# A change to a kernel

A Trainium2 kernel in Tile for eight cores. Each change is traced through the code before it is run; then its result is given, and at the end why.

## The inputs

From the reference program:

~~~python
kernel_name = 'mk_macaron_d1_jaxref_r4_a3cb0b'
~~~

The reference program's inputs, by name, type and shape, before any split over the cores:

~~~text
L0_attn_x: bfloat16 [2, 2048, 256]
L0_attn_Wq: bfloat16 [256, 256]
L0_attn_bq: bfloat16 [256]
L0_attn_Wk: bfloat16 [256, 1024]
L0_attn_bk: bfloat16 [1024]
L0_attn_Wv: bfloat16 [256, 1024]
L0_attn_bv: bfloat16 [1024]
L0_attn_Wo: bfloat16 [1024, 256]
L0_attn_bo: bfloat16 [256]
L0_attn_Wc: bfloat16 [16, 64]
L0_ffn_W_r: bfloat16 [256, 256]
L0_ffn_W_k: bfloat16 [256, 256]
L0_ffn_W_v: bfloat16 [256, 256]
L0_ffn_mu_r: bfloat16 [256]
L0_ffn_mu_k: bfloat16 [256]
~~~

## The kernel

This version passes the check below.

~~~python
import numpy as np
from concourse import bass, mybir
bf16 = mybir.dt.bfloat16
f32 = mybir.dt.float32
AF = mybir.ActivationFunctionType
OP = mybir.AluOpType
ALL = ("core_a", "core_b", "hbm")
G8 = [list(range(8))]
EPS = 1e-5
def input_shard_spec():
    return {
        "L0_attn_x": ("core_a", None, None),
        "L0_attn_Wq": (None, ALL),
        "L0_attn_bq": (ALL,),
        "L0_attn_Wk": (None, ALL),
        "L0_attn_bk": (ALL,),
        "L0_attn_Wv": (None, ALL),
    }
def _select_table():
    t = np.zeros((8, 32, 8), np.float32)
    for c in range(8):
        b, r = divmod(c, 4)
        for i in range(4):
            k = 4 * i + r - 1
            if k >= 0:
                t[c, k, i] = 1.0
                t[c, 8 * (k // 4) + 4 * b + k % 4, 4 + i] = 1.0
    return t
def kernel(tc, ins, outs):
    nc = tc.nc
    x = ins["L0_attn_x"]
    W = {k: ins["L0_ffn_W_" + k] for k in "rkv"}
    table = nc.inline_tensor(_select_table(), name="halo_select")
    from contextlib import ExitStack
    with ExitStack() as es:
        cst = es.enter_context(tc.sbuf_pool(name="cst", bufs=1))
        sm = es.enter_context(tc.sbuf_pool(name="sm", bufs=8))
        wk = es.enter_context(tc.sbuf_pool(name="wk", bufs=4))
        pp = es.enter_context(tc.sbuf_pool(name="pp", bufs=4))
        ps_s = es.enter_context(tc.psum_pool(name="ps_s", bufs=2))
        ps_a = es.enter_context(tc.psum_pool(name="ps_a", bufs=1))
        ps_o = es.enter_context(tc.psum_pool(name="ps_o", bufs=2))
        es.enter_context(tc.manual_schedule())
        def const(shape, dt, name):
            return cst.tile(shape, dt, name=name)
        wld = {k: const([128, 2, 256], bf16, "wld_" + k) for k in "rkv"}
        xb = const([128, 4, 256], bf16, "xb")
        xh = const([16, 256], bf16, "xh")
        sel32 = const([32, 8], f32, "sel32")
        mu = const([128, 2, 2], bf16, "mu")
        wq = const([128, 2, 32], bf16, "wq")
        wc = const([32, 128], bf16, "wc")
        bq = const([32, 1], bf16, "bq")
        bk = const([128, 1], bf16, "bk")
        wkk = const([128, 2, 128], bf16, "wkk")
        wv = const([128, 2, 128], bf16, "wv")
        wo = const([128, 8, 256], bf16, "wo")
        bv = const([128, 8], bf16, "bv")
        bo = const([128, 256], bf16, "bo")
        xa = [const([128, 8, 256], bf16, f"xa{i}") for i in range(4)]
        yr = [const([128, 8, 128], bf16, f"yr{i}") for i in range(4)]
        og = [const([128, 8, 256], bf16, f"og{i}") for i in range(4)]
        hal = const([32, 256], bf16, "hal")
        V = [[const([128, 4, 2, 65], bf16, f"v{b}{i}") for i in range(4)] for b in range(2)]
        ident = const([128, 128], bf16, "ident")
        mhalf = const([128, 4], f32, "mhalf")
        dummy = const([128, 1], f32, "dummy")
        nc.vector.memset(ident[:], 1.0)
        nc.vector.memset(mhalf[:], -0.5)
        pid = nc.sync.partition_id()
        rr = nc.sync.snap(pid % 4) if hasattr(nc.sync, "snap") else pid % 4
        xv = x[0].rearrange("(i q p) f -> q p i f", i=4, q=4, p=128)
        nc.sync.dma_start(out=xb[:, 0, :], in_=xv[bass.ds(rr, 1), :, 0, :].rearrange("o p f -> (o p) f"))
        nc.scalar.dma_start(out=xh[:], in_=x[0].rearrange("(k p) f -> k p f", p=128)[:, 127, :])
        nc.scalar.dma_start(out=wld["k"][:], in_=W["k"].rearrange("(a p) c -> p a c", p=128))
        nc.gpsimd.dma_start(out=mu[:, 0, :], in_=ins["L0_ffn_mu_r"].rearrange("(a p) -> p a", p=128))
        nc.gpsimd.dma_start(out=mu[:, 1, :], in_=ins["L0_ffn_mu_k"].rearrange("(a p) -> p a", p=128))
        nc.scalar.dma_start(out=wld["r"][:], in_=W["r"].rearrange("(a p) c -> p a c", p=128))
        nc.sync.dma_start(out=sel32[:], in_=table[bass.ds(pid, 1), :, :].rearrange("o p f -> (o p) f"))
        nc.sync.dma_start(out=xb[:, 1:4, :], in_=xv[bass.ds(rr, 1), :, 1:4, :].rearrange("o p i f -> (o p) i f"))
        nc.sync.dma_start(out=wld["v"][:], in_=W["v"].rearrange("(a p) c -> p a c", p=128))
        nc.gpsimd.affine_select(out=ident[:], in_=ident[:], pattern=[[-1, 128]], compare_op=OP.is_equal,
                                fill=0.0, base=0, channel_multiplier=1)
        nc.gpsimd.memset(wc[:], 0.0)
        nc.scalar.activation(dummy[:], mhalf[:, 0:1], AF.Exp)
        nc.sync.dma_start(out=wq[:], in_=ins["L0_attn_Wq"].rearrange("(a p) c -> p a c", p=128))
        nc.sync.dma_start(out=wc[0:16, 0:64], in_=ins["L0_attn_Wc"][:, :])
        nc.sync.dma_start(out=wc[16:32, 64:128], in_=ins["L0_attn_Wc"][:, :])
        nc.sync.dma_start(out=bq[:], in_=ins["L0_attn_bq"].rearrange("(p o) -> p o", o=1))
        nc.sync.dma_start(out=bk[:], in_=ins["L0_attn_bk"].rearrange("(p o) -> p o", o=1))
        nc.sync.dma_start(out=wkk[:], in_=ins["L0_attn_Wk"].rearrange("(a p) c -> p a c", p=128))
        nc.sync.dma_start(out=wv[:], in_=ins["L0_attn_Wv"].rearrange("(a p) c -> p a c", p=128))
        nc.sync.dma_start(out=wo[:], in_=ins["L0_attn_Wo"].rearrange("(a p) c -> p a c", p=128))
        nc.sync.dma_start(out=bv[:], in_=ins["L0_attn_bv"].rearrange("(a p) -> p a", p=128))
        nc.sync.dma_start(out=bo[:], in_=ins["L0_attn_bo"][:].partition_broadcast(128))
        cc = es.enter_context(tc.collective(
            replica_groups=G8, sems=16,
            shared_outs=[t[:] for t in xa + yr + og] + [hal[:]]))
        sems = list(cc.sems)
        def bcast(dst, src, **kw):
            s = sems.pop(0)
            inc = cc.remote_dma_broadcast_einops(dst, src, remote_sem=s, **kw)
            cc.wait_inc(s, inc, acquire=[dst])
        def ln_stats(src, n):
            st = sm.tile([n, 6], f32, name="st", tag="st")
            nc.vector.bn_stats(st[:], src)
            mv = sm.tile([n, 2], f32, name="mv", tag="mv")
            nc.vector.bn_aggr(mv[:], st[:])
            ve = sm.tile([n, 1], f32, name="ve", tag="ve")
            nc.vector.tensor_scalar(ve[:], mv[:, 1:2], EPS, None, op0=OP.add)
            rs = sm.tile([n, 1], f32, name="rs", tag="rs")
            nc.gpsimd.tensor_tensor(rs[:], ve[:], mhalf[:n, 0:1], op=OP.pow)
            return mv, rs
        def ln_apply(src, dst, st):
            nc.vector.tensor_scalar(dst, src, st[0][:, 0:1], st[1][:], op0=OP.subtract, op1=OP.mult)
        def transposed(src, dst):
            pt = ps_o.tile([128, 2, 128], bf16, tag="o", name="ptx")
            for ct in range(2):
                nc.tensor.transpose(pt[:, ct, :], src[:, ct * 128:(ct + 1) * 128], ident[:])
            nc.vector.tensor_copy(dst, pt[:])
        wT = {}
        def ffn(xt, resid, out, halo=None):
            pk = ps_o.tile([128, 2, 128], f32, tag="o", name="pk")
            for s in range(2):
                if s == 1 and halo is not None:
                    halo()
                    yield 0.1
                for jt in range(2):
                    for ct in range(2):
                        nc.tensor.matmul(pk[:, jt, :], lhsT=wT["k"][s][:, ct, jt * 128:(jt + 1) * 128],
                                         rhs=xt[:, ct, 1 - s:129 - s], start=(s == 0 and jt == 0 and ct == 0),
                                         stop=(s == 1 and ct == 1), skip_group_check=True)
            rk = wk.tile([128, 2, 128], bf16, name="rk", tag="rk")
            nc.vector.tensor_scalar(rk[:], pk[:], 0.0, None, op0=OP.max)
            pr = ps_o.tile([128, 256], f32, tag="o", name="pr")
            n = 0
            for s in range(2):
                for ct in range(2):
                    nc.tensor.matmul(pr[:], lhsT=xt[:, ct, 1 - s:129 - s], rhs=wT["r"][s][:, ct, :],
                                     start=(n == 0), stop=(n == 3))
                    n += 1
            k2 = wk.tile([128, 2, 128], bf16, name="k2", tag="k2")
            nc.vector.tensor_tensor(k2[:], rk[:], rk[:], op=OP.mult)
            yield 1.0
            th = wk.tile([128, 256], f32, name="th", tag="th")
            nc.scalar.activation(th[:], pr[:], AF.Tanh, scale=0.5)
            pv = ps_o.tile([128, 256], f32, tag="o", name="pv")
            for jt in range(2):
                nc.tensor.matmul(pv[:], lhsT=k2[:, jt, :], rhs=wT["v"][:, jt, :], start=(jt == 0), stop=(jt == 1))
            u = wk.tile([128, 256], f32, name="u", tag="u")
            nc.vector.scalar_tensor_tensor(u[:], th[:], 1.0, pv[:], op0=OP.add, op1=OP.mult)
            nc.vector.tensor_tensor(out, u[:], resid, op=OP.add)
            yield 0.3
        xnh = const([16, 256], bf16, "xnh")
        xt1 = [const([128, 2, 129], bf16, f"xt1_{i}") for i in range(4)]
        x1 = [const([128, 256], f32, f"x1_{i}") for i in range(4)]
        phs = const([128, 2, 4], bf16, "phs")
        def stage1(i):
            st = ln_stats(xb[:, i, :], 128)
            yield 0
            xn = wk.tile([128, 256], bf16, name="xn", tag="xn")
            ln_apply(xb[:, i, :], xn[:], st)
            transposed(xn, xt1[i][:, :, 1:129])
            nc.gpsimd.tensor_copy(xt1[i][:, :, 0:1], phs[:, :, i:i + 1])
            yield 0.2
            yield from ffn(xt1[i], xb[:, i, :], x1[i][:])
            st = ln_stats(x1[i][:], 128)
            yield 0
            xn2 = wk.tile([128, 256], bf16, name="xn2", tag="xn")
            ln_apply(x1[i][:], xn2[:], st)
            xs = wk.tile([128, 2, 128], bf16, name="xs", tag="xs")
            transposed(xn2, xs[:])
            bcast(xa[i][:], xs[:].rearrange("p a t -> p (a t)"), repeat="R p f -> S p R f")
            yield 0.2
        sel = const([32, 8], bf16, "sel")
        muf = const([128, 2, 2], f32, "muf")
        omu = const([128, 2, 2], f32, "omu")
        def prep_weight(k):
            pt = ps_o.tile([128, 2, 256], bf16, tag="o", name="pt")
            for ct in range(2):
                for dt_ in range(2):
                    nc.tensor.transpose(pt[:, ct, dt_ * 128:(dt_ + 1) * 128],
                                        wld[k][:, dt_, ct * 128:(ct + 1) * 128], ident[:])
            if k == "v":
                wT["v"] = const([128, 2, 256], bf16, "wvT")
                nc.scalar.mul(wT["v"][:], pt[:], 0.25)
            else:
                m = 0 if k == "r" else 1
                a = const([128, 2, 256], bf16, f"w{k}T1")
                b_ = const([128, 2, 256], bf16, f"w{k}T2")
                nc.vector.tensor_tensor(a[:], pt[:], muf[:, m, :].unsqueeze(2).to_broadcast([128, 2, 256]), op=OP.mult)
                for ct in range(2):
                    nc.scalar.activation(b_[:, ct, :], pt[:, ct, :], AF.Copy, scale=omu[:, m, ct:ct + 1])
                wT[k] = (a, b_)
        sth = ln_stats(xh[:], 16)
        s1 = [stage1(i) for i in range(4)]
        ln_apply(xh[:], xnh[:], sth)
        nc.vector.tensor_copy(muf[:], mu[:])
        nc.vector.tensor_scalar(omu[:], mu[:], -1.0, 1.0, op0=OP.mult, op1=OP.add)
        prep_weight("k")
        next(s1[0])
        nc.vector.tensor_copy(sel[:], sel32[:])
        ph = ps_o.tile([128, 2, 4], f32, tag="o", name="ph")
        for ct in range(2):
            nc.tensor.matmul(ph[:, ct, :], lhsT=xnh[:, ct * 128:(ct + 1) * 128], rhs=sel[0:16, 0:4],
                             start=True, stop=True)
        nc.vector.tensor_copy(phs[:], ph[:])
        next(s1[0])
        prep_weight("r")
        next(s1[1])
        next(s1[0])
        prep_weight("v")
        next(s1[1])
        next(s1[0])
        next(s1[2])
        next(s1[0])
        wqT = const([32, 2, 128], bf16, "wqT")
        wqc = const([128, 2, 128], bf16, "wqc")
        bqc = const([128, 1], f32, "bqc")
        bkf = const([128, 1], f32, "bkf")
        bvb = const([128, 8, 128], bf16, "bvb")
        bias_o = const([128, 256], f32, "bias_o")
        x1b = [const([128, 256], f32, f"x1b_{i}") for i in range(4)]
        def prep_q():
            nc.vector.tensor_copy(bkf[:], bk[:])
            pq = ps_o.tile([32, 2, 128], bf16, tag="o", name="pq")
            for ct in range(2):
                nc.tensor.transpose(pq[:, ct, :], wq[:, ct, :], ident[:])
            nc.scalar.copy(wqT[:], pq[:])
            pw = ps_o.tile([128, 2, 128], f32, tag="o", name="pw")
            for ct in range(2):
                nc.tensor.matmul(pw[:, ct, :], lhsT=wqT[:, ct, :], rhs=wc[:], start=True, stop=True)
            nc.scalar.copy(wqc[:], pw[:])
            pb = ps_o.tile([128, 1], f32, tag="o", name="pb")
            nc.tensor.matmul(pb[:], lhsT=wc[:], rhs=bq[:], start=True, stop=True)
            nc.scalar.copy(bqc[:], pb[:])
        def prep_bias():
            nc.gpsimd.tensor_copy(bvb[:], bv[:].unsqueeze(2).to_broadcast([128, 8, 128]))
            yield 0
            pbo = ps_o.tile([128, 256], f32, tag="o", name="pbo")
            for kt in range(8):
                nc.tensor.matmul(pbo[:], lhsT=bvb[:, kt, :], rhs=wo[:, kt, :], start=(kt == 0), stop=(kt == 7))
            nc.vector.tensor_tensor(bias_o[:], pbo[:], bo[:], op=OP.add)
            for i in range(4):
                nc.gpsimd.tensor_tensor(x1b[i][:], x1[i][:], bias_o[:], op=OP.add)
            yield 1.0
        for i in range(4):
            for b in range(2):
                nc.gpsimd.memset(V[b][i][:, :, :, 64:65], 1.0)
        qT = [[const([128, 512], bf16, f"qT{b}{i}") for i in range(4)] for b in range(2)]
        kT = [[const([128, 512], bf16, f"kT{b}{i}") for i in range(4)] for b in range(2)]
        Y = [const([128, 8, 128], bf16, f"Y{i}") for i in range(4)]
        rec = const([128, 2, 8, 4], f32, "rec")
        def project(b, i):
            xv_ = xa[i][:].rearrange("p r (a t) -> p a r t", a=2)
            for w_, bias_, dst in ((wqc, bqc, qT[b][i]), (wkk, bkf, kT[b][i])):
                p_ = ps_o.tile([128, 512], f32, tag="o", name="pqk")
                for ct in range(2):
                    nc.tensor.matmul(p_[:], lhsT=w_[:, ct, :], rhs=xv_[:, ct, 4 * b:4 * b + 4, :],
                                     start=(ct == 0), stop=(ct == 1))
                if i == 0 and w_ is wkk:
                    nc.scalar.activation(dst[:], p_[:], AF.Identity, bias=bias_[:])
                else:
                    nc.vector.tensor_scalar(dst[:], p_[:], bias_[:], None, op0=OP.add)
                if i > 0:
                    yield 0.53
            p_ = ps_o.tile([128, 4, 128], f32, tag="o", name="pvv")
            for q in range(4):
                for ct in range(2):
                    nc.tensor.matmul(p_[:, q, :], lhsT=xv_[:, ct, 4 * b + q, :], rhs=wv[:, ct, :],
                                     start=(ct == 0), stop=(ct == 1))
            nc.vector.tensor_copy(V[b][i][:, :, :, 0:64], p_[:].rearrange("p q (h l) -> p q h l", h=2))
            yield 0.53
        def finalize(i):
            pt = ps_o.tile([128, 8, 128], bf16, tag="o", name="pty")
            for kt in range(8):
                nc.tensor.transpose(pt[:, kt, :], yr[i][:, kt, :], ident[:])
            yT = wk.tile([128, 8, 128], bf16, name="yT", tag="yT")
            nc.vector.tensor_copy(yT[:], pt[:])
            yield 0.6
            po = ps_o.tile([128, 256], f32, tag="o", name="po")
            for kt in range(8):
                nc.tensor.matmul(po[:], lhsT=yT[:, kt, :], rhs=wo[:, kt, :], start=(kt == 0), stop=(kt == 7))
            x2 = wk.tile([128, 256], f32, name="x2", tag="x2")
            nc.vector.tensor_tensor(x2[:], po[:], x1b[i][:], op=OP.add)
            st = ln_stats(x2[:], 128)
            yield 1.05
            yield 0
            xn3 = wk.tile([128, 256], bf16, name="xn3", tag="xn3")
            ln_apply(x2[:], xn3[:], st)
            bcast(hal[8 * i:8 * i + 8, :], xn3[127:128, :], repeat="R p f -> S (R p) f")
            xt = wk.tile([128, 2, 129], bf16, name="xt3", tag="xt3")
            transposed(xn3, xt[:, :, 1:129])
            yield 0.2
            yield 0
            def halo():
                ph = ps_o.tile([128, 2, 1], f32, tag="o", name="ph3")
                n = 8 * (i + 1)
                for ct in range(2):
                    nc.tensor.matmul(ph[:, ct, :], lhsT=hal[0:n, ct * 128:(ct + 1) * 128],
                                     rhs=sel[0:n, 4 + i:5 + i], start=True, stop=True)
                nc.vector.tensor_copy(xt[:, :, 0:1], ph[:])
            ob = wk.tile([128, 256], bf16, name="ob", tag="ob")
            yield from ffn(xt, x2[:], ob[:], halo=halo)
            bcast(og[i][:], ob[:], repeat="R p f -> S p R f")
            for b in range(2):
                nc.sync.dma_start(out=outs[0][b, 512 * i:512 * i + 512, :].rearrange("(r p) f -> p r f", p=128),
                                  in_=og[i][:, 4 * b:4 * b + 4, :])
            yield 0
        steps = [(b, g, p) for g in range(8) for b in range(2) for p in range(g + 1)]
        S_t, P_t, acc_t = {}, {}, {}
        def qk(t):
            b, g, p = steps[t]
            S = S_t[t] = ps_s.tile([128, 2, 512], f32, tag="S", name="S")
            for kt in range(2):
                d = 128 if (p == g and kt == 1) else 0
                ki, kq = divmod(2 * p + kt, 4)
                for h in range(2):
                    hs = slice(64 * h, 64 * h + 64)
                    nc.tensor.matmul(S[:, h, 256 * kt:256 * kt + 256 - d],
                                     lhsT=kT[b][ki][hs, kq * 128:(kq + 1) * 128],
                                     rhs=qT[b][g // 2][hs, 256 * (g % 2) + d:256 * (g % 2) + 256],
                                     start=True, stop=True)
        def softexp(t):
            b, g, p = steps[t]
            S = S_t.pop(t)
            P = P_t[t] = pp.tile([128, 2, 512], bf16, tag="P", name="P")
            n = 384 if p == g else 512
            nc.scalar.activation(P[:, :, 0:n], S[:, :, 0:n], AF.Exp, scale=0.125)
            if p == g:
                for kt in range(2):
                    nc.gpsimd.affine_select(out=P[:, :, 256 * kt:256 * kt + 128], in_=P[:, :, 256 * kt:256 * kt + 128],
                                            pattern=[[0, 2], [1, 128]], compare_op=OP.is_ge, fill=0.0,
                                            base=0, channel_multiplier=-1)
        def av(t):
            b, g, p = steps[t]
            P = P_t.pop(t)
            if p == 0:
                acc_t[(b, g)] = [ps_a.tile([128, 2, 2, 65], f32, tag=f"acc{z}", name=f"acc{z}") for z in range(2)]
            acc = acc_t[(b, g)]
            for kt in range(2):
                ki, kq = divmod(2 * p + kt, 4)
                for h in range(2):
                    for qb in range(2):
                        if p == g and kt == 1 and qb == 0:
                            continue
                        col = 256 * kt + 128 * qb - (128 if p == g and kt == 1 else 0)
                        for z in range(2):
                            zs = slice(64 * z, 64 * z + 64)
                            nc.tensor.matmul(acc[z][:, h, qb, :], lhsT=P[zs, h, col:col + 128],
                                             rhs=V[b][ki][zs, kq, h, :],
                                             start=(p == 0 and kt == 0 and h == 0 and qb == 0),
                                             stop=(p == g and kt == qb), skip_group_check=True)
            if p == g:
                lo = wk.tile([128, 2, 2, 65], f32, name="lo", tag="lo")
                nc.vector.tensor_copy(lo[:], acc[0][:])
                u = wk.tile([128, 2, 2, 65], f32, name="su", tag="su")
                nc.vector.tensor_tensor(u[:], lo[:], acc[1][:], op=OP.add)
                rc = rec[:, b, g, :].rearrange("p (h q) -> p h q", h=2)
                nc.vector.reciprocal(rc, u[:, :, :, 64])
                i = g // 2
                s0 = 4 * b + 2 * (g % 2)
                nc.vector.tensor_tensor(
                    Y[i][:, s0:s0 + 2, :].rearrange("p q (h l) -> p h q l", h=2), u[:, :, :, 0:64],
                    rc.unsqueeze(3).to_broadcast([128, 2, 2, 64]), op=OP.mult)
                if g % 2 == 1 and b == 1:
                    bcast(yr[i][:], Y[i][:], rearrange="R p S f -> S p R f")
        def drain(g):
            for _ in g:
                pass
        next(s1[0])
        prep_q()
        next(s1[1])
        next(s1[2])
        proj = {(b, i): project(b, i) for i in range(4) for b in range(2)}
        drain(s1[0])
        for _ in range(2):
            next(s1[1])
        drain(proj[(0, 0)])
        qk(0)
        drain(proj[(1, 0)])
        tasks = []
        seq = [s1[1], proj[(0, 1)], proj[(1, 1)], prep_bias(), s1[2], s1[3]]
        release = {}
        credit = 0.0
        def hop(task):
            try:
                return next(task)
            except StopIteration:
                return None
        active = [s1[1], s1[2], s1[3]]
        waiting = [proj[(0, 1)], proj[(1, 1)], prep_bias(), proj[(0, 2)], proj[(1, 2)], proj[(0, 3)], proj[(1, 3)]]
        ready_at = {}
        rrp = 0
        for t in range(len(steps)):
            b, g, p = steps[t]
            if t + 1 < len(steps):
                b1, g1, p1 = steps[t + 1]
                if p1 == 0 and g1 % 2 == 0:
                    i1 = g1 // 2
                    drain(s1[i1])
                    drain(proj[(b1, i1)])
                qk(t + 1)
            softexp(t)
            if t >= 1:
                av(t - 1)
                bb, gg, p_ = steps[t - 1]
                if bb == 1 and gg % 2 == 1 and p_ == gg and gg < 7:
                    ready_at[t + 2] = finalize(gg // 2)
            if t in ready_at:
                active.insert(0, ready_at.pop(t))
            credit = min(credit + 0.4, 1.2)
            while len(active) < 2 and waiting:
                active.append(waiting.pop(0))
            k = 0
            while credit > 0 and active and k < 3:
                task = active[rrp % len(active)]
                c = hop(task)
                k += 1
                if c is None:
                    active.remove(task)
                    while len(active) < 2 and waiting:
                        active.append(waiting.pop(0))
                else:
                    credit -= c
                    rrp += 1
        av(len(steps) - 1)
        for task in active + waiting:
            drain(task)
        drain(finalize(3))
~~~

## The check

Each version is built for the chip and then run in the instruction-level simulator with its race detector on. The run must end, and the outputs must be finite and agree with the reference within bounds. A version can fail by a data race, a semaphore race, a deadlock, NaN or inf, wrong values, a read of memory that it has not written, or a refusal by the build. The simulator fills memory that was never written with NaN and refuses most reads of bytes that still belong to an earlier tile. Tile gives a tile its slot at its first write; tiles of one tag take their slots in the order in which the code first writes them, while other ready work may be reordered; a deadlock over slots is found when the kernel is built.

## Change 1, to the kernel above

~~~diff
--- before.py
+++ after.py
@@ -37,9 +37,9 @@
         sm = es.enter_context(tc.sbuf_pool(name="sm", bufs=8))
         wk = es.enter_context(tc.sbuf_pool(name="wk", bufs=4))
         pp = es.enter_context(tc.sbuf_pool(name="pp", bufs=4))
-        ps_s = es.enter_context(tc.psum_pool(name="ps_s", bufs=2))
-        ps_a = es.enter_context(tc.psum_pool(name="ps_a", bufs=1))
         ps_o = es.enter_context(tc.psum_pool(name="ps_o", bufs=2))
+        es_x = es.enter_context(ExitStack())
+        ps_x = es_x.enter_context(tc.psum_pool(name="ps_x", bufs=6))
         es.enter_context(tc.manual_schedule())
         def const(shape, dt, name):
             return cst.tile(shape, dt, name=name)
@@ -67,16 +67,16 @@
         dummy = const([128, 1], f32, "dummy")
         nc.vector.memset(ident[:], 1.0)
         nc.vector.memset(mhalf[:], -0.5)
+        nc.scalar.dma_start(out=mu[:, 1, :], in_=ins["L0_ffn_mu_k"].rearrange("(a p) -> p a", p=128))
+        nc.scalar.dma_start(out=wld["k"][:], in_=W["k"].rearrange("(a p) c -> p a c", p=128))
+        nc.scalar.dma_start(out=xh[:], in_=x[0].rearrange("(k p) f -> k p f", p=128)[:, 127, :])
         pid = nc.sync.partition_id()
         rr = nc.sync.snap(pid % 4) if hasattr(nc.sync, "snap") else pid % 4
         xv = x[0].rearrange("(i q p) f -> q p i f", i=4, q=4, p=128)
         nc.sync.dma_start(out=xb[:, 0, :], in_=xv[bass.ds(rr, 1), :, 0, :].rearrange("o p f -> (o p) f"))
-        nc.scalar.dma_start(out=xh[:], in_=x[0].rearrange("(k p) f -> k p f", p=128)[:, 127, :])
-        nc.scalar.dma_start(out=wld["k"][:], in_=W["k"].rearrange("(a p) c -> p a c", p=128))
-        nc.gpsimd.dma_start(out=mu[:, 0, :], in_=ins["L0_ffn_mu_r"].rearrange("(a p) -> p a", p=128))
-        nc.gpsimd.dma_start(out=mu[:, 1, :], in_=ins["L0_ffn_mu_k"].rearrange("(a p) -> p a", p=128))
+        nc.sync.dma_start(out=sel32[:], in_=table[bass.ds(pid, 1), :, :].rearrange("o p f -> (o p) f"))
+        nc.scalar.dma_start(out=mu[:, 0, :], in_=ins["L0_ffn_mu_r"].rearrange("(a p) -> p a", p=128))
         nc.scalar.dma_start(out=wld["r"][:], in_=W["r"].rearrange("(a p) c -> p a c", p=128))
-        nc.sync.dma_start(out=sel32[:], in_=table[bass.ds(pid, 1), :, :].rearrange("o p f -> (o p) f"))
         nc.sync.dma_start(out=xb[:, 1:4, :], in_=xv[bass.ds(rr, 1), :, 1:4, :].rearrange("o p i f -> (o p) i f"))
         nc.sync.dma_start(out=wld["v"][:], in_=W["v"].rearrange("(a p) c -> p a c", p=128))
         nc.gpsimd.affine_select(out=ident[:], in_=ident[:], pattern=[[-1, 128]], compare_op=OP.is_equal,
@@ -101,6 +101,16 @@
             s = sems.pop(0)
             inc = cc.remote_dma_broadcast_einops(dst, src, remote_sem=s, **kw)
             cc.wait_inc(s, inc, acquire=[dst])
+        early = [True]
+        def psum(shape, dt, name):
+            if early[0]:
+                return ps_x.tile(shape, dt, tag="x", name=name)
+            return ps_o.tile(shape, dt, tag="o", name=name)
+        def copy_out(dst, src):
+            if early[0]:
+                nc.scalar.copy(dst, src)
+            else:
+                nc.vector.tensor_copy(dst, src)
         def ln_stats(src, n):
             st = sm.tile([n, 6], f32, name="st", tag="st")
             nc.vector.bn_stats(st[:], src)
@@ -113,44 +123,50 @@
             return mv, rs
         def ln_apply(src, dst, st):
             nc.vector.tensor_scalar(dst, src, st[0][:, 0:1], st[1][:], op0=OP.subtract, op1=OP.mult)
-        def transposed(src, dst):
-            pt = ps_o.tile([128, 2, 128], bf16, tag="o", name="ptx")
+        def transposed(src):
+            pt = psum([128, 2, 128], bf16, "ptx")
             for ct in range(2):
                 nc.tensor.transpose(pt[:, ct, :], src[:, ct * 128:(ct + 1) * 128], ident[:])
-            nc.vector.tensor_copy(dst, pt[:])
+            return pt
         wT = {}
         def ffn(xt, resid, out, halo=None):
-            pk = ps_o.tile([128, 2, 128], f32, tag="o", name="pk")
+            pk = psum([128, 2, 128], f32, "pk")
             for s in range(2):
                 if s == 1 and halo is not None:
                     halo()
-                    yield 0.1
                 for jt in range(2):
                     for ct in range(2):
                         nc.tensor.matmul(pk[:, jt, :], lhsT=wT["k"][s][:, ct, jt * 128:(jt + 1) * 128],
                                          rhs=xt[:, ct, 1 - s:129 - s], start=(s == 0 and jt == 0 and ct == 0),
                                          stop=(s == 1 and ct == 1), skip_group_check=True)
             rk = wk.tile([128, 2, 128], bf16, name="rk", tag="rk")
-            nc.vector.tensor_scalar(rk[:], pk[:], 0.0, None, op0=OP.max)
-            pr = ps_o.tile([128, 256], f32, tag="o", name="pr")
+            if early[0]:
+                nc.scalar.activation(rk[:], pk[:], AF.Relu)
+            else:
+                nc.vector.tensor_scalar(rk[:], pk[:], 0.0, None, op0=OP.max)
+            pr = psum([128, 256], f32, "pr")
             n = 0
             for s in range(2):
                 for ct in range(2):
                     nc.tensor.matmul(pr[:], lhsT=xt[:, ct, 1 - s:129 - s], rhs=wT["r"][s][:, ct, :],
                                      start=(n == 0), stop=(n == 3))
                     n += 1
+            if early[0]:
+                yield 0.8
             k2 = wk.tile([128, 2, 128], bf16, name="k2", tag="k2")
             nc.vector.tensor_tensor(k2[:], rk[:], rk[:], op=OP.mult)
-            yield 1.0
             th = wk.tile([128, 256], f32, name="th", tag="th")
             nc.scalar.activation(th[:], pr[:], AF.Tanh, scale=0.5)
-            pv = ps_o.tile([128, 256], f32, tag="o", name="pv")
+            if not early[0]:
+                yield 0.8
+            pv = psum([128, 256], f32, "pv")
             for jt in range(2):
                 nc.tensor.matmul(pv[:], lhsT=k2[:, jt, :], rhs=wT["v"][:, jt, :], start=(jt == 0), stop=(jt == 1))
+            if early[0]:
+                yield 0.3
             u = wk.tile([128, 256], f32, name="u", tag="u")
             nc.vector.scalar_tensor_tensor(u[:], th[:], 1.0, pv[:], op0=OP.add, op1=OP.mult)
             nc.vector.tensor_tensor(out, u[:], resid, op=OP.add)
-            yield 0.3
         xnh = const([16, 256], bf16, "xnh")
         xt1 = [const([128, 2, 129], bf16, f"xt1_{i}") for i in range(4)]
         x1 = [const([128, 256], f32, f"x1_{i}") for i in range(4)]
@@ -160,60 +176,68 @@
             yield 0
             xn = wk.tile([128, 256], bf16, name="xn", tag="xn")
             ln_apply(xb[:, i, :], xn[:], st)
-            transposed(xn, xt1[i][:, :, 1:129])
+            pt = transposed(xn)
+            if early[0]:
+                yield 0.1
+            copy_out(xt1[i][:, :, 1:129], pt[:])
             nc.gpsimd.tensor_copy(xt1[i][:, :, 0:1], phs[:, :, i:i + 1])
-            yield 0.2
+            yield 0
             yield from ffn(xt1[i], xb[:, i, :], x1[i][:])
             st = ln_stats(x1[i][:], 128)
             yield 0
             xn2 = wk.tile([128, 256], bf16, name="xn2", tag="xn")
             ln_apply(x1[i][:], xn2[:], st)
+            pt = transposed(xn2)
+            if early[0]:
+                yield 0.1
             xs = wk.tile([128, 2, 128], bf16, name="xs", tag="xs")
-            transposed(xn2, xs[:])
+            copy_out(xs[:], pt[:])
+            yield 0
             bcast(xa[i][:], xs[:].rearrange("p a t -> p (a t)"), repeat="R p f -> S p R f")
-            yield 0.2
         sel = const([32, 8], bf16, "sel")
         muf = const([128, 2, 2], f32, "muf")
         omu = const([128, 2, 2], f32, "omu")
-        def prep_weight(k):
-            pt = ps_o.tile([128, 2, 256], bf16, tag="o", name="pt")
+        wT["v"] = const([128, 2, 256], bf16, "wvT")
+        for k in "kr":
+            wT[k] = (const([128, 2, 256], bf16, f"w{k}T1"), const([128, 2, 256], bf16, f"w{k}T2"))
+        def weight_t(k):
+            pt = ps_x.tile([128, 2, 256], bf16, tag="x", name="pt")
             for ct in range(2):
                 for dt_ in range(2):
                     nc.tensor.transpose(pt[:, ct, dt_ * 128:(dt_ + 1) * 128],
                                         wld[k][:, dt_, ct * 128:(ct + 1) * 128], ident[:])
-            if k == "v":
-                wT["v"] = const([128, 2, 256], bf16, "wvT")
-                nc.scalar.mul(wT["v"][:], pt[:], 0.25)
-            else:
-                m = 0 if k == "r" else 1
-                a = const([128, 2, 256], bf16, f"w{k}T1")
-                b_ = const([128, 2, 256], bf16, f"w{k}T2")
-                nc.vector.tensor_tensor(a[:], pt[:], muf[:, m, :].unsqueeze(2).to_broadcast([128, 2, 256]), op=OP.mult)
-                for ct in range(2):
-                    nc.scalar.activation(b_[:, ct, :], pt[:, ct, :], AF.Copy, scale=omu[:, m, ct:ct + 1])
-                wT[k] = (a, b_)
+            return pt
         sth = ln_stats(xh[:], 16)
+        nc.vector.tensor_copy(muf[:, 1, :], mu[:, 1, :])
+        nc.vector.tensor_scalar(omu[:, 1, :], mu[:, 1, :], -1.0, 1.0, op0=OP.mult, op1=OP.add)
+        ptk = weight_t("k")
+        for s, m_ in ((0, muf), (1, omu)):
+            for ct in range(2):
+                nc.scalar.activation(wT["k"][s][:, ct, :], ptk[:, ct, :], AF.Copy, scale=m_[:, 1, ct:ct + 1])
         s1 = [stage1(i) for i in range(4)]
         ln_apply(xh[:], xnh[:], sth)
-        nc.vector.tensor_copy(muf[:], mu[:])
-        nc.vector.tensor_scalar(omu[:], mu[:], -1.0, 1.0, op0=OP.mult, op1=OP.add)
-        prep_weight("k")
         next(s1[0])
         nc.vector.tensor_copy(sel[:], sel32[:])
-        ph = ps_o.tile([128, 2, 4], f32, tag="o", name="ph")
+        nc.vector.tensor_copy(muf[:, 0, :], mu[:, 0, :])
+        nc.vector.tensor_scalar(omu[:, 0, :], mu[:, 0, :], -1.0, 1.0, op0=OP.mult, op1=OP.add)
+        ptr = weight_t("r")
+        for ct in range(2):
+            nc.scalar.activation(wT["r"][1][:, ct, :], ptr[:, ct, :], AF.Copy, scale=omu[:, 0, ct:ct + 1])
+        ph = ps_x.tile([128, 2, 4], f32, tag="x", name="ph")
         for ct in range(2):
             nc.tensor.matmul(ph[:, ct, :], lhsT=xnh[:, ct * 128:(ct + 1) * 128], rhs=sel[0:16, 0:4],
                              start=True, stop=True)
+        next(s1[0])
         nc.vector.tensor_copy(phs[:], ph[:])
         next(s1[0])
-        prep_weight("r")
+        next(s1[1])
+        nc.vector.tensor_tensor(wT["r"][0][:], ptr[:], muf[:, 0, :].unsqueeze(2).to_broadcast([128, 2, 256]), op=OP.mult)
+        next(s1[0])
+        ptv = weight_t("v")
+        nc.scalar.mul(wT["v"][:], ptv[:], 0.25)
         next(s1[1])
         next(s1[0])
-        prep_weight("v")
         next(s1[1])
-        next(s1[0])
-        next(s1[2])
-        next(s1[0])
         wqT = const([32, 2, 128], bf16, "wqT")
         wqc = const([128, 2, 128], bf16, "wqc")
         bqc = const([128, 1], f32, "bqc")
@@ -222,31 +246,28 @@
         bias_o = const([128, 256], f32, "bias_o")
         x1b = [const([128, 256], f32, f"x1b_{i}") for i in range(4)]
         def prep_q():
-            nc.vector.tensor_copy(bkf[:], bk[:])
-            pq = ps_o.tile([32, 2, 128], bf16, tag="o", name="pq")
+            pq = psum([32, 2, 128], bf16, "pq")
             for ct in range(2):
                 nc.tensor.transpose(pq[:, ct, :], wq[:, ct, :], ident[:])
             nc.scalar.copy(wqT[:], pq[:])
-            pw = ps_o.tile([128, 2, 128], f32, tag="o", name="pw")
+            yield
+            pw = psum([128, 2, 128], f32, "pw")
             for ct in range(2):
                 nc.tensor.matmul(pw[:, ct, :], lhsT=wqT[:, ct, :], rhs=wc[:], start=True, stop=True)
             nc.scalar.copy(wqc[:], pw[:])
-            pb = ps_o.tile([128, 1], f32, tag="o", name="pb")
+            pb = psum([128, 1], f32, "pb")
             nc.tensor.matmul(pb[:], lhsT=wc[:], rhs=bq[:], start=True, stop=True)
             nc.scalar.copy(bqc[:], pb[:])
+            nc.scalar.copy(bkf[:], bk[:])
         def prep_bias():
             nc.gpsimd.tensor_copy(bvb[:], bv[:].unsqueeze(2).to_broadcast([128, 8, 128]))
             yield 0
-            pbo = ps_o.tile([128, 256], f32, tag="o", name="pbo")
+            yield 0
+            pbo = psum([128, 256], f32, "pbo")
             for kt in range(8):
                 nc.tensor.matmul(pbo[:], lhsT=bvb[:, kt, :], rhs=wo[:, kt, :], start=(kt == 0), stop=(kt == 7))
             nc.vector.tensor_tensor(bias_o[:], pbo[:], bo[:], op=OP.add)
-            for i in range(4):
-                nc.gpsimd.tensor_tensor(x1b[i][:], x1[i][:], bias_o[:], op=OP.add)
             yield 1.0
-        for i in range(4):
-            for b in range(2):
-                nc.gpsimd.memset(V[b][i][:, :, :, 64:65], 1.0)
         qT = [[const([128, 512], bf16, f"qT{b}{i}") for i in range(4)] for b in range(2)]
         kT = [[const([128, 512], bf16, f"kT{b}{i}") for i in range(4)] for b in range(2)]
         Y = [const([128, 8, 128], bf16, f"Y{i}") for i in range(4)]
@@ -254,17 +275,16 @@
         def project(b, i):
             xv_ = xa[i][:].rearrange("p r (a t) -> p a r t", a=2)
             for w_, bias_, dst in ((wqc, bqc, qT[b][i]), (wkk, bkf, kT[b][i])):
-                p_ = ps_o.tile([128, 512], f32, tag="o", name="pqk")
+                p_ = psum([128, 512], f32, "pqk")
                 for ct in range(2):
                     nc.tensor.matmul(p_[:], lhsT=w_[:, ct, :], rhs=xv_[:, ct, 4 * b:4 * b + 4, :],
                                      start=(ct == 0), stop=(ct == 1))
-                if i == 0 and w_ is wkk:
+                if early[0] and w_ is wkk:
                     nc.scalar.activation(dst[:], p_[:], AF.Identity, bias=bias_[:])
                 else:
                     nc.vector.tensor_scalar(dst[:], p_[:], bias_[:], None, op0=OP.add)
-                if i > 0:
-                    yield 0.53
-            p_ = ps_o.tile([128, 4, 128], f32, tag="o", name="pvv")
+                yield 0.53
+            p_ = psum([128, 4, 128], f32, "pvv")
             for q in range(4):
                 for ct in range(2):
                     nc.tensor.matmul(p_[:, q, :], lhsT=xv_[:, ct, 4 * b + q, :], rhs=wv[:, ct, :],
@@ -272,13 +292,15 @@
             nc.vector.tensor_copy(V[b][i][:, :, :, 0:64], p_[:].rearrange("p q (h l) -> p q h l", h=2))
             yield 0.53
         def finalize(i):
-            pt = ps_o.tile([128, 8, 128], bf16, tag="o", name="pty")
+            tail = i == 3
+            nc.gpsimd.tensor_tensor(x1b[i][:], x1[i][:], bias_o[:], op=OP.add)
+            pt = psum([128, 8, 128], bf16, "pty")
             for kt in range(8):
                 nc.tensor.transpose(pt[:, kt, :], yr[i][:, kt, :], ident[:])
             yT = wk.tile([128, 8, 128], bf16, name="yT", tag="yT")
             nc.vector.tensor_copy(yT[:], pt[:])
-            yield 0.6
-            po = ps_o.tile([128, 256], f32, tag="o", name="po")
+            yield 0.55
+            po = psum([128, 256], f32, "po")
             for kt in range(8):
                 nc.tensor.matmul(po[:], lhsT=yT[:, kt, :], rhs=wo[:, kt, :], start=(kt == 0), stop=(kt == 7))
             x2 = wk.tile([128, 256], f32, name="x2", tag="x2")
@@ -288,25 +310,30 @@
             yield 0
             xn3 = wk.tile([128, 256], bf16, name="xn3", tag="xn3")
             ln_apply(x2[:], xn3[:], st)
+            pt = transposed(xn3)
+            xt = wk.tile([128, 2, 129], bf16, name="xt3", tag="xt3")
+            copy_out(xt[:, :, 1:129], pt[:])
+            yield 0.1
             bcast(hal[8 * i:8 * i + 8, :], xn3[127:128, :], repeat="R p f -> S (R p) f")
-            xt = wk.tile([128, 2, 129], bf16, name="xt3", tag="xt3")
-            transposed(xn3, xt[:, :, 1:129])
-            yield 0.2
+            yield 0
             yield 0
             def halo():
-                ph = ps_o.tile([128, 2, 1], f32, tag="o", name="ph3")
+                ph = psum([128, 2, 1], f32, "ph3")
                 n = 8 * (i + 1)
                 for ct in range(2):
                     nc.tensor.matmul(ph[:, ct, :], lhsT=hal[0:n, ct * 128:(ct + 1) * 128],
                                      rhs=sel[0:n, 4 + i:5 + i], start=True, stop=True)
                 nc.vector.tensor_copy(xt[:, :, 0:1], ph[:])
             ob = wk.tile([128, 256], bf16, name="ob", tag="ob")
-            yield from ffn(xt, x2[:], ob[:], halo=halo)
+            if not tail:
+                halo()
+                yield 0.05
+            yield from ffn(xt, x2[:], ob[:], halo=halo if tail else None)
+            yield 0
             bcast(og[i][:], ob[:], repeat="R p f -> S p R f")
             for b in range(2):
                 nc.sync.dma_start(out=outs[0][b, 512 * i:512 * i + 512, :].rearrange("(r p) f -> p r f", p=128),
                                   in_=og[i][:, 4 * b:4 * b + 4, :])
-            yield 0
         steps = [(b, g, p) for g in range(8) for b in range(2) for p in range(g + 1)]
         S_t, P_t, acc_t = {}, {}, {}
         def qk(t):
@@ -363,68 +390,101 @@
                 nc.vector.tensor_tensor(
                     Y[i][:, s0:s0 + 2, :].rearrange("p q (h l) -> p h q l", h=2), u[:, :, :, 0:64],
                     rc.unsqueeze(3).to_broadcast([128, 2, 2, 64]), op=OP.mult)
-                if g % 2 == 1 and b == 1:
-                    bcast(yr[i][:], Y[i][:], rearrange="R p S f -> S p R f")
-        def drain(g):
-            for _ in g:
+        def hop(task):
+            for c in task:
+                return c
+            return None
+        def drain(task):
+            for _ in task:
                 pass
-        next(s1[0])
-        prep_q()
-        next(s1[1])
-        next(s1[2])
+        pq_ = prep_q()
+        hop(s1[0])
+        hop(s1[1])
+        hop(s1[2])
+        hop(s1[1])
+        hop(s1[0])
+        hop(s1[2])
+        hop(s1[0])
+        hop(s1[1])
+        hop(s1[2])
+        hop(s1[0])
+        hop(pq_)
+        hop(s1[3])
+        hop(s1[2])
+        drain(pq_)
+        hop(s1[1])
+        hop(s1[3])
+        hop(s1[2])
+        hop(s1[1])
+        for b in range(2):
+            for i in range(4):
+                nc.gpsimd.memset(V[b][i][:, :, :, 64:65], 1.0)
+        hop(s1[3])
         proj = {(b, i): project(b, i) for i in range(4) for b in range(2)}
-        drain(s1[0])
-        for _ in range(2):
-            next(s1[1])
-        drain(proj[(0, 0)])
+        hop(proj[(0, 0)])
+        hop(s1[1])
+        hop(proj[(0, 0)])
+        hop(proj[(0, 0)])
+        hop(s1[2])
+        early[0] = False
+        es_x.close()
+        ps_s = es.enter_context(tc.psum_pool(name="ps_s", bufs=2))
+        ps_a = es.enter_context(tc.psum_pool(name="ps_a", bufs=1))
         qk(0)
-        drain(proj[(1, 0)])
-        tasks = []
-        seq = [s1[1], proj[(0, 1)], proj[(1, 1)], prep_bias(), s1[2], s1[3]]
-        release = {}
+        bias_task = prep_bias()
+        active = [proj[(1, 0)], s1[2]]
+        waiting = [s1[3], proj[(0, 1)], proj[(1, 1)], bias_task, proj[(0, 2)], proj[(1, 2)], proj[(0, 3)], proj[(1, 3)]]
+        start_at = {}
+        sends = {}
         credit = 0.0
-        def hop(task):
-            try:
-                return next(task)
-            except StopIteration:
-                return None
-        active = [s1[1], s1[2], s1[3]]
-        waiting = [proj[(0, 1)], proj[(1, 1)], prep_bias(), proj[(0, 2)], proj[(1, 2)], proj[(0, 3)], proj[(1, 3)]]
-        ready_at = {}
-        rrp = 0
+        turn = 0
+        def run_background(credit):
+            nonlocal turn
+            done = set()
+            while credit > 0:
+                while len(active) < 2 and waiting:
+                    active.append(waiting.pop(0))
+                cand = [a_ for a_ in active if id(a_) not in done]
+                if not cand:
+                    break
+                task = cand[turn % len(cand)]
+                c = hop(task)
+                if c is None:
+                    active.remove(task)
+                else:
+                    done.add(id(task))
+                    credit -= c
+                    turn += 1
+            return credit
         for t in range(len(steps)):
             b, g, p = steps[t]
             if t + 1 < len(steps):
                 b1, g1, p1 = steps[t + 1]
                 if p1 == 0 and g1 % 2 == 0:
-                    i1 = g1 // 2
-                    drain(s1[i1])
-                    drain(proj[(b1, i1)])
+                    drain(s1[g1 // 2])
+                    drain(proj[(b1, g1 // 2)])
                 qk(t + 1)
             softexp(t)
+            for i in sends.pop(t, ()):
+                bcast(yr[i][:], Y[i][:], rearrange="R p S f -> S p R f")
+            if t in start_at:
+                drain(bias_task)
+                active.insert(0, start_at.pop(t))
+            credit = min(credit + (0.4 if p < g else 0.3), 1.0)
+            late = t >= 1 and steps[t - 1][2] == 0
+            if late:
+                credit = run_background(credit)
             if t >= 1:
                 av(t - 1)
                 bb, gg, p_ = steps[t - 1]
                 if bb == 1 and gg % 2 == 1 and p_ == gg and gg < 7:
-                    ready_at[t + 2] = finalize(gg // 2)
-            if t in ready_at:
-                active.insert(0, ready_at.pop(t))
-            credit = min(credit + 0.4, 1.2)
-            while len(active) < 2 and waiting:
-                active.append(waiting.pop(0))
-            k = 0
-            while credit > 0 and active and k < 3:
-                task = active[rrp % len(active)]
-                c = hop(task)
-                k += 1
-                if c is None:
-                    active.remove(task)
-                    while len(active) < 2 and waiting:
-                        active.append(waiting.pop(0))
-                else:
-                    credit -= c
-                    rrp += 1
+                    sends[t + 2] = [gg // 2]
+                    start_at[t + 4] = finalize(gg // 2)
+            if not late:
+                credit = run_background(credit)
         av(len(steps) - 1)
         for task in active + waiting:
             drain(task)
+        bcast(yr[3][:], Y[3][:], rearrange="R p S f -> S p R f")
+        early_tail = True
         drain(finalize(3))
~~~

### Trace

1. The diff, hunk by hunk.
 - Pools: `ps_s` and `ps_a` open later. `ps_x` (6 buffers, tag "x") opens after `ps_o`, inside nested stack `es_x`.
 - Loads: both `mu` DMAs move from gpsimd to scalar; the `sel32` line moves up in the text, its place on sync unchanged.
 - Helpers `psum` and `copy_out` choose on `early[0]`; `transposed` returns its PSUM tile.
 - `ffn`, `stage1`: new yields, and ScalarE Relu when early.
 - Weight preparation is split; `prep_q` becomes a generator.
 - `x1b` moves into `finalize`; the V memsets move down.
 - `finalize`: copy before the `hal` send; `halo` before `ffn` unless `tail`.
 - `av` loses its send; `sends` and `start_at` take it over. `run_background` and the hand-written hops are new; `hop` is rewritten.

2. PSUM space. Early: `ps_o` 2 banks + `ps_x` 6 banks = 8 of 8. The largest x tile is `pvv` or `pqk`, 512 fp32 = 2048 bytes, one bank. After `es_x.close()`: `ps_s` has 2 tiles of 2*512*4 = 4096 bytes = 4 banks; `ps_a` has two tags of 2*2*65*4 = 1040 bytes, padded to a bank each = 2. With `ps_o` that is 8. `ps_x` opened after `ps_o`, so it is the top PSUM pool when it closes.

3. Does a generator hold an x tile across the close? Early stops of `stage1`: Y0 stats, Y1 `ptx`, Y2 copied, Y3 `pr` filled, Y4 `pv` filled, Y5 second stats, Y6 second `ptx`, Y7 `xs` copied, then the send. Before the hop list s1[0] stands at Y4 and s1[1] at Y2. The list takes s1[0] through Y5, Y6, Y7 to its send; s1[1] through Y3 to Y7 and its send; s1[2] from Y0 to Y5; s1[3] to Y2. At Y5 `pv` has been read by `u`; at Y2 `ptx` has been copied. `proj[(0, 0)]` has made all three evacuations and `pq_` is drained. No later read of an x tile remains.

4. Slot cycle over six x slots? First writes in order: 1 ptk, 2 ptr, 3 ph, 4 ptx0, 5 pk0, 6 pr0, 7 ptv, 8 ptx1, 9 pv0, 10 pk1, 11 pr1, 12 pv1, 13 ptx0', 14 ptx2, 15 pq, 16 pk2, 17 pr2, 18 pw, 19 pb, 20 ptx1', 21 ptx3, 22 pv2, 23 to 25 proj. Tile 8 can take the slot of 2: the `wT["r"][0]` multiply reads `ptr` before `next(s1[0])` reaches Y3. Tile 9 can take the slot of 3: `phs` was copied earlier. Tile 12 can take the slot of 6: `th` of s1[0] came at Y4. Tile 22 can take the slot of 16: `rk` read it at Y3. Tile 23 can take the slot of 17: `th` of s1[2] precedes `pv2`. Every reader is written before the writer that may need its slot.

5. Two `ps_o` slots with `early[0]` false. In `ffn`, `th` reads `pr` before `yield 0.8`, and `pv` is read by `u` with no yield between. `stage1` and `finalize` copy `ptx` at once. `project` and `prep_bias` evacuate before each yield. In the tail, `pk` takes one slot and `ph3` the other; `ph3` is copied, `rk` reads `pk`, then `pr` follows. No o tile crosses a yield.

6. Weights and names. `wT["k"][0]` is scaled by `muf[:, 1, ct]` and `[1]` by `omu[:, 1, ct]`, matching the former m = 1. Both slices are written before the activations. `wT["r"][1]` and `[0]` are written before s1[0] reaches Y3, and `wT["v"]` before Y4. `phs` is written before s1[0] reaches Y2, which reads `phs[:, :, 0:1]`.

7. Engine legality. ScalarE reads bf16 and fp32 PSUM in `copy_out`, Relu and Identity, writing SBUF; the Trainium skill's PSUM page allows reads of any dtype there. The gpsimd add on `x1b` touches only SBUF. `ptr` is read by ScalarE and VectorE; that pair on one bank would collide unsynchronised, but the framework orders two engines on one bank of a tensor.

8. Background order: could `proj[(0, 2)]` read `xa[2]` before its send is written? At t=0 `proj[(1, 0)]` is drained by the look-ahead; the background moves s1[2] to its copy and s1[3] through 0.8, credit -0.5. At t=2 credit is 0.2: s1[2] sends, s1[3] finishes `x1`, `proj[(0, 1)]` takes 0.53. At t=4 s1[3] copies; at t=5 it sends. `proj[(0, 2)]` still waits behind two projections and the bias. Exhausted tasks return None and are removed. The generators survive `return c` because the lists hold them.

9. `sends` and `start_at`. Block g=1 ends at step 5, whose `av` runs at t=6: send at 8, start at 10. For g=3: step 19, t=20, send 22, start 24. For g=5: step 41, t=42, send 44, start 46. Each send follows the last Y write and precedes the `yr` read. `drain(bias_task)` precedes every start, so `bias_o` exists; `x1[i]` was drained at `g1 == 2*i`. For i=3 the send stands before `drain(finalize(3))`.

10. `hal` rows: `halo` of i reads rows 0 to 8(i+1), so earlier finalizes must have sent. `finalize(0)` sends on its fifth hop from t=10; `finalize(1)` reaches `halo` on its seventh hop, at most one hop a call, so t=30 at the earliest. Background cost is about 0.8+3.2+1+6.4+7.65 = 19 against roughly 72*0.38 = 27 of credit, so no finalize should remain long or reach the final drain out of order. The turn rotation could delay one task, but twenty trips leave room.

11. Semaphores: 4 `xa` + 4 `yr` + 4 `hal` + 4 `og` = 16 pops of 16, each semaphore used once, in the same order on all cores. `xs`, `ob` and `xn3` have four slots for four uses.

12. Softmax path: `run_background` may now precede `av` when the previous step has p = 0. Background tasks touch neither `acc` nor P; the single `acc` slots are read at p == g before the next block's first matmul. V's ones column is set before the first projection.

13. Forecast: no fault found. The riskiest access is the first S write over banks of the closed `ps_x`; it is closed by every x tile having its last reader written before `es_x.close()`, with the framework left to order the bank reuse. The remaining doubt is closing a pool inside the open schedule and collective contexts.

Verdict before the run: it passes the check (chance of passing: 82 in 100).

### Result

The version passed the check.

## Why change 1 passed

A near version deadlocked:

~~~text
concourse.bass_interp.DeadlockException: Deadlock detected!
Core 0, ins I-507, BassTilePoolBoundary (release boundary of pool ps_x) from kernel.py::430 deadlocked waiting for instruction I-554, InstActivation from kernel.py::158 to complete in instruction I-507
Core 0, ins I-508, BassTilePoolBoundary (alloc boundary of pool ps_s) from kernel.py::431 deadlocked waiting for instruction I-507, BassTilePoolBoundary (release boundary of pool ps_x) from kernel.py::430 to complete in instruction I-508
[cut]
~~~

From that version to this one (the hunks that bear on the fault; 8 others are left out):

~~~diff
--- before.py
+++ after.py
@@ -152,13 +152,17 @@
                                      start=(n == 0), stop=(n == 3))
                     n += 1
-            yield 0.8
+            if early[0]:
+                yield 0.8
             k2 = wk.tile([128, 2, 128], bf16, name="k2", tag="k2")
             nc.vector.tensor_tensor(k2[:], rk[:], rk[:], op=OP.mult)
             th = wk.tile([128, 256], f32, name="th", tag="th")
             nc.scalar.activation(th[:], pr[:], AF.Tanh, scale=0.5)
+            if not early[0]:
+                yield 0.8
             pv = psum([128, 256], f32, "pv")
             for jt in range(2):
                 nc.tensor.matmul(pv[:], lhsT=k2[:, jt, :], rhs=wT["v"][:, jt, :], start=(jt == 0), stop=(jt == 1))
-            yield 0.3
+            if early[0]:
+                yield 0.3
             u = wk.tile([128, 256], f32, name="u", tag="u")
             nc.vector.scalar_tensor_tensor(u[:], th[:], 1.0, pv[:], op0=OP.add, op1=OP.mult)
@@ -426,5 +427,4 @@
         hop(proj[(0, 0)])
         hop(s1[2])
-        hop(s1[3])
         early[0] = False
         es_x.close()
~~~

The place most likely to break is the swap of `ps_x` for `ps_s` and `ps_a` at `es_x.close()`: all eight PSUM banks are taken on either side, so the new pools need the old banks back. The pass holds because no read of a `ps_x` tile is issued after the close. `s1[3]` receives three hops and stops after `copy_out`, holding no such tile. `s1[2]` receives six and stops after `u` has read `pv`. `proj[(0, 0)]` has evacuated its three tiles.

The near version had a fourth `hop(s1[3])` just before `early[0] = False`. That hop fills `pr` and stops at `yield 0.8`, so `nc.scalar.activation(th[:], pr[:], AF.Tanh, scale=0.5)` is issued after the close. Counting from the hunk header puts that line at 158, the line named for I-554. Making the yield conditional would not help there, as `early[0]` is still True.

The message supplies the rule: the release boundary I-507 waits for I-554, and I-508, the alloc of `ps_s`, waits for I-507. The cycle's return leg is cut. Likely `th` sits on ScalarE behind `softexp(0)`, which needs `S` from `qk(0)`, hence `ps_s`; `tc.manual_schedule()` keeps ScalarE's instructions in the order written.

On a chip. No chip run of this version is shown, and a pass in the simulator leaves that open.

The trace in hindsight. Step 3 decided it: its stops, "s1[3] to Y2" and `s1[2]` at Y5, recount correctly, as does step 4's order of 25 tiles. The result settles step 13's doubt about closing a pool inside the open contexts, for the simulator only. Step 10 rests partly on an estimate: the cost total of 19 and the credit of about 27 are right, yet they do not themselves prove the order of the `hal` sends and reads; that no fault appeared is shown by the run. Step 7's bank ordering and step 13's bank reuse rest on the framework. Whether the near version's other yields, which let `ps_o` tiles cross, would also have failed is not run.

To carry over. When a change closes a PSUM pool between hand-stepped generators and reopens its banks, count each generator's hops to the close and check that every tile of the closed pool has had its last reader issued before it.
